# A change to a kernel

A Trainium2 kernel in raw Bass. Each change is traced through the code before it is run; then its result is given, and at the end why.

## The inputs

From the reference program:

~~~python
kernel_name = 'mk_flamingo_gated_d1_seqx_r4_0e168e'
~~~

The reference program's inputs, by name, type and shape:

~~~text
x: float32 [4, 1024, 256]
ctx_1024: float32 [4, 77, 256]
mask_BxS2_if1: int32 [4, 77]
g_xattn: float32 [1]
g_ffn: float32 [1]
L0_xattn_Wq: float32 [256, 256]
L0_xattn_Wk: float32 [256, 256]
L0_xattn_Wv: float32 [256, 256]
L0_xattn_Wo: float32 [256, 256]
L0_ffn_Wr: float32 [48, 256]
L0_ffn_W1: float32 [48, 4, 256, 256]
L0_ffn_b1: float32 [48, 4, 256]
L0_ffn_W2: float32 [48, 4, 256, 64]
L0_ffn_b2: float32 [48, 4, 64]
~~~

## The kernel

This version passes the check below. Parts that the changes do not touch are left out, as marked.

~~~python
from contextlib import ExitStack
import concourse.bass as bass
from concourse import mybir
F32 = mybir.dt.float32
BF16 = mybir.dt.bfloat16
I32 = mybir.dt.int32
U32 = mybir.dt.uint32
ALU = mybir.AluOpType
ACT = mybir.ActivationFunctionType
AX = mybir.AxisListType
one = bass.ds
P = 128
B, N, D = 4, 1024, 256
NK = 77
H, DK = 16, 16
DV = DK + 1
E, S, M, KO = 48, 4, 256, 64
KC = D // P
TOK = B * N
NT = TOK // P
# ... lines 21 to 23 left out
FLAT = HH * NK
ROWS = 32
RG = P // ROWS
HR = ROWS // DK
WIDE = KC * HR * NK
PV_AT, LG_AT = WIDE, 512 - P
CH = 124
NCH = -(-FLAT // CH)
# ... lines 32 to 37 left out
NG = NT // LT
# ... lines 39 to 44 left out
W = 12
# ... lines 46 to 48 left out
XG = 8
# ... lines 50 to 53 left out
TLAG, SLAG, DLAG, OLAG, GLAG = 1, 2, 3, 4, 5
SETS = NT // 8
# ... lines 56 to 59 left out
EARLY_WARM, CTX_WARM, STEP_WARM = 10, 2, 6
JUMP = 6
ISSUES = 43
STATS_AT = {2: (1,), 3: (2, 3), 4: (4, 5), 5: (6,), 6: (7,)}
FIRST = 6
FOLD = 1 + 2 * SORT
# ... lines 66 to 83 stand in the diff
    n = min(CH, FLAT - a)
    return a, n, a // NK, (a + n - 1) // NK - a // NK + 1
def behind(e, piece):
    return ISSUES * ((S + 1) * (e - W) + piece) // ((S + 1) * (E - W)) + 1
def there(k, lag):
    return not isinstance(k, int) or 0 <= k - lag < NT
def past(t, back):
    return not isinstance(t, int) or t >= back
def apart(eng, s, value):
    value = value if isinstance(value, int) else eng.to_reg(value)
    eng.wait_ge(s["ready"], 1)
# ... lines 95 to 98 left out
def build(nc, x, ctx_in, mask, g_xattn, g_ffn, Wq, Wk, Wv, Wo, Wr, W1, b1, W2, b2, out):
    normed = nc.dram_tensor("normed", [TOK, D], F32, kind="Internal").ap()
    table = nc.dram_tensor("table", [E * NL * CAP, 2], F32, kind="Internal").ap()
    idtab = nc.dram_tensor("idtab", [E * NL * CAP, 1], U32, kind="Internal").ap()
    out_rows = out.rearrange("b n d -> (b n) d")
    with ExitStack() as ctx:
        def sb(name, shape, dt=F32):
# ... lines 106 to 113 stand in the diff
        s = {n: ctx.enter_context(nc.semaphore(n)) for n in names}
        x_in = [ctx.enter_context(nc.semaphore(f"x_in{i}")) for i in range(2 * B + 2)]
        x2_stored = [ctx.enter_context(nc.semaphore(f"x2_stored{i}")) for i in range(2)]
        w_in = [ctx.enter_context(nc.semaphore(f"w_in{i}")) for i in range(W)]
# ... lines 118 to 120 left out
        xall = sb("xall", [P, NT, D])
        proj = sb("proj", [P, 4 * KC * D + B * KC * NCH * 3 * DV])
        wq, wk, wv, wo = (proj[:, i * KC * D:(i + 1) * KC * D].rearrange("p (k n) -> p k n", k=KC) for i in range(4))
        keyroom = sb("keyroom", [P, 4928])
        kblk = keyroom[:, 0:B * KC * HR * NK].rearrange("p (a f) -> p a f", a=B * KC)
        vblk = proj[0:CH, 4 * KC * D:].rearrange("p (b q w) -> p b q w", b=B, q=KC * NCH)
        wrT = sb("wrT", [P, KC, E])
        b1T = sb("b1T", [P, E * S, 2])
        mask_col = sb("mask_col", [NK, B], I32)
        keep_col = sb("keep_col", [NK, B])
        causal = sb("causal", [P, NK], BF16)
        ident = sb("ident", [P, P])
# ... lines 133 to 136 left out
        gate_in = sb("gate_in", [P, 2])
        filler = sb("filler", [1, 4])
        gate = sb("gate", [P, 2])
        xn = sb("xn", [P, 2, D])
        xT = sb("xT", [P, 2, KC, P])
        qT = sb("qT", [P, 2, KC, P])
        prob = sb("prob", [P, 2, H * NK])
        probT = sb("probT", [P, 2, KC * NCH, P])
        early_t, early_p = probT[:].rearrange("p a q t -> p (a q t)"), prob[:].rearrange("p a f -> p (a f)")
        ctx_sb = early_t[0:NK, 0:B * D].rearrange("p (b d) -> p b d", b=B)
        ctxT = early_t[:, B * D:B * D + KC * B * NK].rearrange("p (c n) -> p c n", c=KC)
        lists = sb("lists", [LP, 2, NG, CAP])
        lval, ids = lists[:, 0], lists[:, 1].bitcast(U32)
        early_l = lists[0:NK].rearrange("p a g c -> p (a g c)")
        vaug = early_l[:, 0:B * H * DV].rearrange("p (b h d) -> p b h d", b=B, h=H)
        b1_sb = early_p[0:2 * E, B * H * DV:B * H * DV + 2 * M].rearrange("p (a m) -> p a m", a=2)
        wr_sb = early_p[0:E, B * H * DV + 2 * M:B * H * DV + 2 * M + D]
        shifted = early_l[:, B * H * DV:B * H * DV + 2 * CH + NK]
        b2_at = B * H * DV + 2 * M + D + 2 * CH + NK
        b2_sb = early_p[0:E, b2_at:b2_at + D]
        after = B * D + KC * B * NK
        kept_ctxT = early_t[:, after:after + KC * B * NK].rearrange("p (c n) -> p c n", c=KC)
        top = sb("top", [P, 2, H])
        den = sb("den", [P, 2, H])
        o_sb = sb("o_sb", [P, 2, D])
        oT = sb("oT", [P, 2, KC, P])
        x2 = sb("x2", [P, 2, D])
        x2T = sb("x2T", [P, 2, KC, P])
        ln1 = [sb(f"ln1_{n}", [P, *w]) for n, w in (("st", (SETS, 6)), ("mv", (NT, 2)), ("var", (NT, 1)),
                                                    ("rstd", (NT, 2)))]
        mask_row, keep_row, scratch, kept_of = (
            t[0:NK].rearrange(how)[:, 0:B * NK].rearrange("p (b k) -> p b k", b=B)
# ... lines 169 to 174 stand in the diff
        ln2 = [sb(f"ln2_{n}", [P, 2, w]) for n, w in (("st", 6), ("mv", 2), ("var", 1), ("rstd", 2))]
        logit = sb("logit", [LP, GB * GT * P])
        work = sb("work", [LP, 3, GT * P])
# ... lines 178 to 182 left out
        w1 = [sb(f"w1_{i}", [P, S, KC, M])[:] for i in range(KEPT)]
        w2 = [sb(f"w2_{i}", [P, S, 2, KO])[:] for i in range(KEPT)]
        W1S, W2S = S * KC * M, S * 2 * KO
# ... lines 186 to 192 left out
        b2T = sb("b2T", [P, S // 2, E])
# ... lines 194 to 203 left out
        both = sb("both", [LP, E])
# ... lines 205 to 228 left out
        tab = prob[0:LP].rearrange("p a f -> p (a f)")[:, 0:NG * CAP * 2].rearrange("p (l c w) -> p l c w", l=NG, w=2)
        xpairs = xall[:].rearrange("p (n u) d -> p n u d", u=2)
        xt_ps, q_psum = bank[2][:, 0:D], bank[2][:, D:2 * D]
        ot_ps, y_psum = bank[3][:, 0:D], bank[3][:, D:2 * D]
# ... lines 233 to 238 stand in the diff
        block = ctx.enter_context(nc.Block())
        @block.sync
        def _(sp):
            def load_x(b, u, j=0, n=4):
                at = u * HALF + j * P
                sp.dma_start(xpairs[:, 4 * b + j:4 * b + j + n, u, :],
                             x[b, at:at + n * P, :].rearrange("(j p) d -> p j d", p=P)).then_inc(x_in[2 * b + u + (2 * B if n < 4 and not j else 0)], 16)
            def load_w1(e, *slices):
                for sl in slices or range(S):
# ... lines 248 to 254 left out
            def load_proj(dst, src, sem):
                sp.dma_start(dst, src.rearrange("(k p) n -> p k n", p=P)).then_inc(s[sem], 16)
            sp.dma_start(ctx_sb, ctx_in.rearrange("b k d -> k b d")).then_inc(s["ctx_in"], 16)
            load_proj(wv, Wv, "wv_in")
# ... lines 259 to 266 stand in the diff
                load_x(i // 2, i % 2)
            for e in range(KEPT):
                load_w1(e)
# ... lines 270 to 295 left out
            for e in range(W, E):
# ... lines 297 to 300 left out
                sp.wait_ge(s["issued"], behind(e, S))
# ... lines 302 to 305 left out
        def _(pool):
            made = [0]
            def make(ins):
                made[0] += 1
                ins.then_inc(s["consts"], 1)
                pool.wait_ge(s["consts"], made[0])
            def affine(t, compare, fill, base, pattern, channel):
                make(pool.affine_select(out=t, in_=t, compare_op=compare, fill=fill, base=base, pattern=pattern,
                                        channel_multiplier=channel))
            make(pool.memset(ident[:], 0.0))
            affine(ident[:], ALU.not_equal, 1.0, 0, [[-1, P]], 1)
            make(pool.memset(shifted, 0.0))
# ... lines 318 to 323 stand in the diff
            make(pool.memset(minus_half[:], -0.5))
            make(pool.memset(logit[:], 0.0))
            for i, (n, by) in enumerate((("filed", 4), ("taken", 1), ("ready", 1))):
                pool.memset(filler[:, i:i + 1], 0.0).then_inc(s[n], by)
            make(pool.tensor_copy(ident16[:], ident[:]))
            make(pool.memset(zeros, 0.0))
# ... lines 330 to 335 stand in the diff
            for t in (both, lim, wz, counts, cuts, run):
                make(pool.memset(t[:], 0.0))
            make(pool.memset(unit[:], 1.0))
            make(pool.tensor_copy(both[0:E], ident[0:E, 0:E]))
            make(pool.tensor_copy(both[G2:LP], ident[0:E, 0:E]))
            make(pool.tensor_copy(both16[:], both[:]))
            assert made[0] == C_READY
            def rstd(n, i, w, ln, ready, last, mid, done):
                _, mv, var, to = ln
                pool.wait_ge(s[ready], last)
                pool.tensor_scalar(var[:, i:i + w, :], mv[:, i:i + w, 1:2], EPS, None, ALU.add).then_inc(s[mid], 1)
# ... lines 347 to 355 stand in the diff
                                 ).then_inc(s["filed"], 1)
                pool.tensor_scalar(ids_by_step[:, q:q + 1, :], i8[:, v:v + 1].rearrange("p a r w -> p a (r w)"),
                                   listbase[:, q // LT:q // LT + 1], None, ALU.add).then_inc(s["filed"], 1)
            def first_rstd(g):
                rstd(g, SETS * g, SETS, ln1, "aggr1", SETS * g + SETS, "var1", "rstd1")
            def subtract_top(t):
                v = t % 2
                pool.wait_ge(s["top_done"], t + 1)
                p = prob[:, v, :].rearrange("p (h k) -> p h k", h=H)
                pool.tensor_tensor(p, top[:, v, :].rearrange("p (h a) -> p h a", a=1).broadcast_to([P, H, NK]), p,
                                   ALU.subtract).then_inc(s["p_sub"], 1)
            def step(k):
                if there(k, GLAG):
                    t = k - GLAG
                    rstd(2 * t, t % 2, 1, ln2, "aggr2", t + 1, "var2", "var2")
                    pool.wait_ge(s["var2"], 2 * t + 2)
                    pool.tensor_scalar(ln2[3][:, t % 2, 1:2], ln2[1][:, t % 2, 0:1], ln2[3][:, t % 2, 0:1], -1.0, ALU.mult,
# ... lines 373 to 383 stand in the diff
                    file(k - PICK - 1, (k - PICK - 1) % 2)
            first_rstd(0)
            for k in range(NT + GLAG):
# ... lines 387 to 389 left out
            assert q + 1 == STEPS - LT
            make(pool.iota(slot_i.bitcast(I32), pattern=[[1, CAP]], base=0, channel_multiplier=0))
            make(pool.iota(base_i.bitcast(I32), pattern=[[1, CAP]], base=0, channel_multiplier=NL * CAP))
            make(pool.memset(base_f, 0.0))
            make(pool.tensor_copy(slot_f, slot_i.bitcast(I32)))
            make(pool.tensor_copy(base_f[0:E], base_i[0:E].bitcast(I32)))
# ... lines 396 to 400 left out
            pool.wait_ge(s["pt_ps"], len(GROUPS) * NT)
# ... lines 402 to 423 left out
            def scatter(e):
# ... lines 425 to 427 left out
                pool.indirect_dma_start(out_rows, bass.IndirectOffsetOnAxis(ap=meta[:, e, 0:1].bitcast(U32), axis=0),
                                        yo[:, e % 2, :], None, compute_op=ALU.add).then_inc(s["scattered"], 16)
# ... lines 430 to 459 left out
        def _(dve):
            prep = [0]
            def link(ins, more=False):
                prep[0] += 1
                ins.then_inc(s["v_prep"], 1)
                if not more:
                    dve.wait_ge(s["v_prep"], prep[0])
            def statistics(g):
                for i in range(2):
                    dve.wait_ge(x_in[g // 2 * 2 + i + (0 if g else 2 * B)], 16)
                for i in range(SETS):
                    if g:
                        dve.wait_ge(s["aggr1"], SETS * (g - 1) + i + 1)
                    dve.bn_stats(ln1[0][:, i, :], xall[:, SETS * g + i, :]).then_inc(s["stat1"], 1)
                for i in range(SETS):
                    dve.wait_ge(s["stat1"], SETS * g + i + 1)
                    dve.bn_aggr(ln1[1][:, SETS * g + i, :], ln1[0][:, i, :]).then_inc(s["aggr1"], 1)
            link(dve.memset(bank[1][:], 0.0))
            dve.wait_ge(s["p_prep"], 1)
            for c in range(KC):
                link(dve.tensor_copy(ctxT[:, c, :], score_ps[:, c, 0:B * NK]), True)
            assert prep[0] == V_CTX
            dve.wait_ge(s["mask_in"], 32)
            link(dve.tensor_scalar(keep_col[:], mask_col[:], 0.0, None, ALU.not_equal), True)
            link(dve.tensor_scalar(keep_row, mask_row, 0.0, None, ALU.not_equal))
            dve.wait_ge(s["consts"], C_EARLIER)
# ... lines 486 to 527 stand in the diff
                    i = CHUNKS[at]
                    _, rows, _, nh = chunk(i)
                    link(dve.tensor_copy(vblk[0:rows].rearrange("p b (c i) w -> p c b i w", c=KC)
                                         [:, :, :, i, 0:nh * DV], block_ps(at)), True)
# ... lines 532 to 556 left out
            def tops(t):
                v = t % 2
                dve.wait_ge(s["s_out"], t + 1)
                if t >= 2:
                    dve.wait_ge(s["p_sub"], t - 1)
                dve.tensor_reduce(top[:, v, :], prob[:, v, :].rearrange("p (h k) -> p h k", h=H), AX.X, ALU.min
                                  ).then_inc(s["top_done"], 1)
            def weighted(t):
                v = t % 2
                pv = pv_psum.rearrange("p c (h d) -> p c h d", d=DV)
                inverse = den[:, v, :].rearrange("p (c h a) -> p c h a", c=KC, a=1)
                dve.wait_ge(s["pv_ps"], KC * t + KC)
                dve.reciprocal(inverse, pv[:, :, :, DK:DV]).then_inc(s["den_done"], 1)
                dve.wait_ge(s["den_done"], t + 1)
                if t >= 2:
                    dve.wait_ge(s["oT_ps"], t - 1)
                dve.tensor_tensor(o_sb[:, v, :].rearrange("p (c h d) -> p c h d", c=KC, d=DK), pv[:, :, :, 0:DK],
                                  inverse.broadcast_to([P, KC, HH, DK]), ALU.mult).then_inc(s["o_ready"], 1)
            def first_sum(t):
                dve.wait_ge(s["y_ps"], t + 1)
                dve.scalar_tensor_tensor(out=xall[:, t:t + 1, :], in0=y_psum.rearrange("p (a d) -> p a d", a=1),
                                         scalar=gate[:, 0:1], in1=xall[:, t:t + 1, :], op0=ALU.mult,
                                         op1=ALU.add).then_inc(s["x1_ready"], 1)
            def second_stats(t):
                dve.wait_ge(s["x1_ready"], t + 1)
                dve.bn_stats(ln2[0][:, t % 2, :], xall[:, t:t + 1, :]).then_inc(s["stat2"], 1)
# ... lines 583 to 586 left out
            def fold(n=1):
                for i in range(folded[0], min(folded[0] + n, FOLDS)):
                    folded[0] += 1
                    if i < CHAIN:
# ... lines 591 to 596 left out
                        if stage == 0:
                            ins = dve.tensor_tensor(b, a if l > 1 else lval[:, 0, :], lval[:, l, ::-1], ALU.max)
                        else:
                            ins = compare(dve, a, b, 1, CAP >> stage, part)
                    elif i < CHAIN + FOLD + 1:
# ... lines 602 to 607 left out
                        elif part == 0:
                            dve.wait_ge(s["filed"], 2 * LT * 5 + 4)
                            ins = dve.tensor_tensor(b[:, 0:CAP], folds[SORT % 2], lval[:, 4, ::-1], ALU.max)
                        else:
                            dve.wait_ge(s["filed"], 2 * LT * 7 + 4)
                            ins = dve.tensor_tensor(b[:, CAP:2 * CAP], lval[:, 5, :], lval[:, 6, ::-1], ALU.max)
                    else:
# ... lines 615 to 618 left out
                        if stage == 0:
                            both_of = pairs[SORT % 2]
                            ins = dve.tensor_tensor(b, both_of[:, 0:CAP], both_of[:, CAP:2 * CAP][:, ::-1], ALU.max)
                        else:
                            ins = compare(dve, a, b, 1, CAP >> stage, part)
                    ins.then_inc(s["premerge"], 1)
            def step(k):
                q, at = k - PICK, (k - PICK) % LT
                picking, folding = k >= PICK, folded[0] < CHAIN and k > PICK + 2 * LT
# ... lines 628 to 639 stand in the diff
                        statistics(g)
                if picking:
                    take_out(q, at, 0)
# ... lines 643 to 668 left out
            def last_step(k):
# ... lines 670 to 687 left out
                if there(k, OLAG) and not there(k, DLAG):
                    second_stats(k - OLAG)
                take_out(q, at, 2)
                places_of(q, at, 2)
                if there(k, OLAG) and not there(k, DLAG):
                    second_aggr(k - OLAG)
                most_of(q, at, 3)
                if there(k, DLAG):
                    weighted(k - DLAG)
                take_out(q, at, 3)
# ... lines 698 to 704 stand in the diff
                        statistics(g)
            for k in range(NT + SLAG, NT + GLAG):
                last_step(k)
# ... lines 708 to 714 left out
            assert folded[0] == FOLDS
# ... lines 716 to 723 left out
            dve.wait_ge(s["consts"], C_MERGE)
# ... lines 725 to 770 left out
            dve.wait_ge(s["turn"], 1)
            dve.tensor_copy(slot_of[:], bank[0][:, 0:E]).then_inc(s["slots_ready"], 1)
# ... lines 773 to 776 left out
            def biased(e):
# ... lines 778 to 780 left out
                for c in range(S // 2):
                    dve.tensor_scalar(yT[:, e % 2, c, :], bank[3 - 2 * (e % 2)][:, c * P:(c + 1) * P],
                                      b2T[:, c, e:e + 1], None, ALU.add).then_inc(s["yT_sb"], 1)
# ... lines 784 to 801 left out
        def _(act):
            for dst, src, sem in (
                    (mask_row, mask.rearrange("(a b) k -> a b k", a=1).broadcast_to([NK, B, NK]), "mask_in"),
                    (mask_col[:].rearrange("p (b a) -> p b a", a=1), mask.rearrange("b (k a) -> k b a", a=1), "mask_in"),
                    (gate_in[:, 0:1], g_xattn.rearrange("(a b) -> a b", a=1).broadcast_to([P, 1]), "small_in"),
                    (gate_in[:, 1:2], g_ffn.rearrange("(a b) -> a b", a=1).broadcast_to([P, 1]), "small_in"),
                    (wr_sb, Wr, "small_in"),
                    (b1_sb, b1.rearrange("e s m -> (e s) m").rearrange("(a p) m -> p a m", a=2), "small_in"),
# ... lines 810 to 823 stand in the diff
                    act.activation(dst[:, v, :, :], src.rearrange("p (c t) -> p c t", c=KC), ACT.Copy, scale=scale
                                   ).then_inc(s[done], 1)
                def probs_out(g):
                    t, v = k - DLAG, (u + DLAG) % 2
                    q0, q1 = GROUPS[g]
                    act.wait_ge(s["pt_ps"], 3 * t + g + 1)
                    act.activation(probT[0:CH, v, q0:q1, :], bank[g % 2][0:CH, 0:P * (q1 - q0)]
                                   .rearrange("p (q t) -> p q t", t=P), ACT.Copy).then_inc(s["pt_sb"], 1)
                if there(k, SLAG):
                    t, v = k - SLAG, (u + SLAG) % 2
# ... lines 834 to 843 stand in the diff
                    probs_out(0)
                    probs_out(1)
                if there(k, GLAG):
# ... lines 847 to 851 left out
                    act.activation(x2[:, v, :], xall[:, t, :], ACT.Identity, bias=ln2[3][:, v, 1:2],
                                   scale=ln2[3][:, v, 0:1]).then_inc(s["x2_ready"], 1)
                if k < NT + SLAG and there(k, OLAG):
                    turn_out(k - OLAG, (u + OLAG) % 2, "oT_ps", ot_ps, oT, "oT_sb")
# ... lines 856 to 870 left out
                if there(k, SLAG):
                    t, v = k - SLAG, (u + SLAG) % 2
                    act.wait_ge(s["p_sub"], t + 1)
                    act.activation(prob[:, v, :], prob[:, v, :], ACT.Exp).then_inc(s["p_exp"], 1)
# ... lines 875 to 881 left out
            act.activation(tab[:, :, :, 1], vexp, ACT.Copy, scale=wz[:, 0:1]).then_inc(s["exp_done"], 1)
# ... lines 883 to 899 left out
        def _(pe):
            def warm(n, to=bank[3][:, 0:P]):
                for _ in range(n):
                    pe.matmul(to, ident[:], ident[:], start=True, stop=True)
            pe.wait_ge(s["consts"], C_IDENT)
            warm(EARLY_WARM)
            pe.wait_ge(s["ctx_in"], 16)
            pe.wait_ge(s["consts"], C_SHIFTED)
            for c in range(KC):
                for b in range(B):
                    mm = pe.transpose(score_ps[:, c, b * NK:(b + 1) * NK], ctx_sb[:, b, c * P:(c + 1) * P],
                                      ident[0:NK, 0:NK])
            mm.then_inc(s["p_prep"], 1)
# ... lines 913 to 930 stand in the diff
                for k in range(KC):
                    mm = pe.matmul(score_ps[:, 2 + c, 0:B * NK], wk[:, k, c * P:(c + 1) * P], kept_ctxT[:, k, :],
                                   start=(k == 0), stop=(k == KC - 1))
            mm.then_inc(s["p_prep"], 1)
            vheads = vaug.rearrange("p b (c h) d -> p c b h d", c=KC)
            def value_blocks(a, b):
                for at in range(a, b):
                    start, n, h0, nh = chunk(CHUNKS[at])
                    for h in range(nh):
                        first = CH - (NK * (h0 + h) - start)
                        mm = pe.matmul(block_ps(at)[:, :, :, h * DV:(h + 1) * DV], shifted[:, first:first + n],
                                       vheads[:, :, :, h0 + h, :], start=True, stop=True)
                mm.then_inc(s["p_prep"], 1)
            def turn_params():
                pe.wait_ge(s["small_in"], 80)
                for c in range(KC):
                    pe.transpose(bank[0][:, c * E:(c + 1) * E], wr_sb[:, c * P:(c + 1) * P], ident[0:E, 0:E])
                    pe.transpose(bank[0][:, (KC + c) * E:(KC + c + 1) * E], b2_sb[:, c * P:(c + 1) * P], ident[0:E, 0:E])
                for c in range(2):
                    for a in range(2):
                        mm = pe.transpose(bank[1][:, (2 * c + a) * 2 * E:(2 * c + a + 1) * 2 * E], b1_sb[:, a, c::2],
                                          ident[0:2 * E, 0:2 * E])
                mm.then_inc(s["p_prep"], 1)
            def turn(dst, src, v, done):
                for c in range(KC):
                    mm = pe.transpose(dst[:, c * P:(c + 1) * P], src[:, v, c * P:(c + 1) * P], ident[:])
                mm.then_inc(s[done], 1)
            def turn_probs(k, u, g):
                t, v = k - DLAG, (u + DLAG) % 2
                if g == 0:
                    pe.wait_ge(s["p_exp"], t + 1)
                    if past(t, 1):
                        pe.wait_ge(s["pt_sb"], 3 * t)
                elif g == 2:
                    pe.wait_ge(s["pt_sb"], 3 * t + 1)
                q0, q1 = GROUPS[g]
                for q in range(q0, q1):
                    a, n, _, _ = chunk(q % NCH)
                    a += FLAT * (q // NCH)
                    mm = pe.transpose(bank[g % 2][0:n, (q - q0) * P:(q - q0 + 1) * P], prob[:, v, a:a + n], ident[:])
                mm.then_inc(s["pt_ps"], 1)
# ... lines 972 to 976 left out
            def project(t):
                pe.wait_ge(s["oT_sb"], t + 1)
                for i in range(KC):
                    mm = pe.matmul(y_psum, oT[:, t % 2, i, :], wo[:, i, :], start=(i == 0), stop=(i == KC - 1))
                mm.then_inc(s["y_ps"], 1)
# ... lines 982 to 984 left out
            def logits(k, t):
# ... lines 986 to 989 left out
                if there(k, SLAG):
                    pe.wait_ge(s["s_out"], k - SLAG + 1)
                for i in range(KC):
                    mm = pe.matmul(lg_psum[G2 * v:G2 * v + E, :], wrT[:, i, :], x2T[:, v, i, :],
                                   start=(i == 0), stop=(i == KC - 1))
                mm.then_inc(s["lg_ps"], 1)
            def values(k, c):
                t, v = k - DLAG, (k - DLAG) % 2
                if c == 0:
                    pe.wait_ge(s["pt_sb"], 3 * t + 2)
                    if there(k, SLAG):
                        pe.wait_ge(s["s_out"], k - SLAG + 1)
                    if past(t, 1):
                        pe.wait_ge(s["o_ready"], t)
                for q in range(NCH):
                    _, n, h0, nh = chunk(q)
                    if c * NCH + q == GROUPS[2][0]:
                        pe.wait_ge(s["pt_sb"], 3 * t + 3)
                    mm = pe.matmul(pv_psum[:, c, h0 * DV:(h0 + nh) * DV], probT[0:n, v, c * NCH + q, :],
                                   vblk[0:n, t // 8, c * NCH + q, 0:nh * DV], start=(q == 0), stop=(q == NCH - 1),
                                   skip_group_check=True)
                mm.then_inc(s["pv_ps"], 1)
            def step(k, u):
                if there(k, SLAG):
                    t, v = k - SLAG, (u + SLAG) % 2
                    pe.wait_ge(s["q_sb"], t + 1)
                    if t >= 1:
                        pe.wait_ge(s["s_out"], t)
# ... lines 1018 to 1022 left out
                    for c in range(KC):
                        for g in range(RG):
                            mm = pe.matmul(score_out[:, g, c, :], qT[ROWS * g:ROWS * (g + 1), v, c, :],
                                           kblk[ROWS * g:ROWS * (g + 1), t // 8 * KC + c, :], start=(c == 0),
                                           stop=(not masked and c == KC - 1), skip_group_check=True)
                    if masked:
                        for g in range(RG):
                            mm = pe.matmul(score_ps[:, g, 0:WIDE], ident16[:], causal[:].rearrange(
# ... lines 1031 to 1045 stand in the diff
                    pe.wait_ge(s["v_prep"], V_BLOCKS)
                if k < NT + SLAG:
                    if there(k, DLAG):
                        turn_probs(k, u, 0)
                        turn_probs(k, u, 1)
# ... lines 1051 to 1063 stand in the diff
                    if there(k, GLAG):
                        turn_normed(k - GLAG)
                    if there(k, DLAG):
                        values(k, 1)
                    if there(k, GLAG):
                        logits(k, k - GLAG)
                    if there(k, OLAG):
                        project(k - OLAG)
                else:
                    if there(k, OLAG):
                        turn_sums(k - OLAG)
# ... lines 1075 to 1077 left out
                    if there(k, OLAG):
                        project(k - OLAG)
                    if there(k, DLAG):
                        turn_probs(k, u, 2)
                    turn_normed(k - GLAG)
                    if there(k, DLAG):
# ... lines 1084 to 1095 stand in the diff
                if k == DLAG + 1:
                    warm(STEP_WARM)
                step(k, k % 8)
            pe.wait_ge(s["consts"], C_MERGE)
            pe.matmul(bank[0][:, 0:E], base_f, both[:], start=True, stop=False)
            for g in range(NG):
                pe.wait_ge(s["merge"], MERGE_CUTS + g + 1)
                mm = pe.matmul(bank[0][:, 0:E], steps16[:, g, :], both16[:], start=False, stop=(g + 1 == NG))
            mm.then_inc(s["turn"], 1)
            warm(WARM)
            def turn_tokens(e):
# ... lines 1107 to 1109 left out
                for c in range(KC):
                    mm = pe.transpose(bank[2][:, D * (e % 2) + c * P:D * (e % 2) + (c + 1) * P], xg[e % XG][:, c::2],
                                      ident[:])
                mm.then_inc(s["xg_ps"], 1)
            def hidden(e, half):
# ... lines 1115 to 1119 left out
                for m in range(NM // 2 * half, NM // 2 * (half + 1)):
                    sl, c = divmod(m, 2)
                    for k in range(KC):
                        mm = pe.matmul(h_psum[e % 2][:, m, :], w1[e % W][:, sl, k, c::2], xgT[:, e % 2, k, :],
                                       start=(k == 0), stop=(k == KC - 1))
                mm.then_inc(s["h_ps"], 1)
            def output(e):
# ... lines 1127 to 1129 left out
                for pair in range(S // 2):
                    for c in range(2):
                        for half in range(2):
                            sl = 2 * pair + half
                            mm = pe.matmul(bank[3 - 2 * (e % 2)][KO * half:KO * (half + 1), pair * P:(pair + 1) * P],
                                           w2[e % W][:, sl, c, :], hT[:, e % 2, 2 * sl + c, :],
                                           start=(c == 0), stop=(c == 1))
                mm.then_inc(s["y2_ps"], 1)
            def turn_back(e):
# ... lines 1139 to 1141 left out
                for c in range(S // 2):
                    mm = pe.transpose(bank[0][:, c * P:(c + 1) * P], yT[:, e % 2, c, :], ident[:])
                mm.then_inc(s["back_ps"], 1)
# ... lines 1145 to 1174 left out
~~~

## The check

Each version is built for the chip and then run in the instruction-level simulator with its race detector on. The run must end, and the outputs must be finite and agree with the reference within bounds. A version can fail by a data race, a semaphore race, a deadlock, NaN or inf, wrong values, a read of memory that it has not written, or a refusal by the build. The simulator fills memory that was never written with NaN and refuses most reads of bytes that still belong to an earlier tile.

## Change 1, to the kernel above

~~~diff
--- before.py
+++ after.py
@@ -66,18 +66,21 @@
 CHAIN = 3 * FOLD
 FOLDS = CHAIN + 2 * FOLD + 1
 V_CTX = 1 + KC
-V_KEPT = V_CTX + 9
+V_KEPT = V_CTX + 7
 V_KEPT_CTX = V_KEPT + KC
-V_VALUES = V_KEPT_CTX + 1 + B
-V_KEYS = V_VALUES + 1 + HR
-V_PARAMS = V_KEYS + 3
-V_FIRST = V_PARAMS + 3
+V_CENTRED = V_KEPT_CTX + 1
+V_KEYS = V_CENTRED + 1 + HR
+V_VALUES = V_KEYS + 3
+V_FIRST = V_VALUES + 3
 V_BLOCKS = V_FIRST + NCH - 3
-C_IDENT, C_SHIFTED, C_EARLIER, C_HEADS, C_ALL = 2, 4, 6, 9, 14
-C_READY = C_ALL + 13
+C_IDENT, C_SHIFTED, C_EARLIER, C_MEAN, C_HEADS, C_ALL = 2, 4, 6, 7, 10, 15
+C_MASKS = C_ALL + 2
+C_READY = C_MASKS + 13
 C_MERGE = C_READY + 5
-A_GATE = 1
-A_KEYS = A_GATE + HR
+A_KEYS = HR
+A_GATE = A_KEYS + 1
+A_PARAMS = A_GATE + 3
+A_VALUES = A_PARAMS + 2
 MERGE_LIM, MERGE_SUM, MERGE_CUTS = 21, 36, 42
 def chunk(i):
     a = CH * i
@@ -106,8 +109,8 @@
             return ctx.enter_context(nc.sbuf_tensor(name, shape, dt))
         score_ps = ctx.enter_context(nc.psum_tensor("score_ps", [P, 4, 512], F32))
         bank = [ctx.enter_context(nc.psum_tensor(f"bank{i}", [P, 512], F32)) for i in range(4)]
-        names = """ready ctx_in wk_in wv_in wts_in mask_in small_in consts v_prep a_prep p_prep
-            stat1 aggr1 var1 rstd1 xn_ready xT_ps xT_sb q_ps q_sb s_ps top_done p_exp pt_ps pt_sb pv_ps den_done
+        names = """ready ctx_in wk_in wv_in wq_in wo_in mask_in small_in consts v_prep a_prep p_prep
+            stat1 aggr1 var1 rstd1 xT_ps xT_sb q_ps q_sb s_ps top_done p_exp pt_ps pt_sb pv_ps den_done
             o_ready s_out p_sub oT_ps oT_sb y_ps x1_ready stat2 aggr2 var2 rstd2 x2_ready x2T_ps x2T_sb lg_ps lg_sb
             issued eight places taken filed out_stored premerge tab_ids ids_stored merge exp_done turn table_stored slots_ready
             xg_ps xg_sb h_ps h_act y2_ps yT_sb back_ps yo_ready scattered""".split()
@@ -169,6 +172,8 @@
             for t, how in ((o_sb, "p a d -> p (a d)"), (x2, "p a d -> p (a d)"), (x2T, "p a c t -> p (a c t)"),
                            (oT, "p a c t -> p (a c t)")))
         mask_row = mask_row.bitcast(I32)
+        inverse = xT[0:NK].rearrange("p a c t -> p (a c t)")[:, 0:B * NK].rearrange("p (b k) -> p b k", b=B)
+        mean_of = qT[:, 0, 0, :]
         earlier = x2[0:NK].rearrange("p a d -> p (a d)")[:, B * NK:(B + 1) * NK]
         zeros = xn[:, 1, 0:NK]
         count, first_kept = (xn[0:NK, 0, i * B:(i + 1) * B] for i in range(2))
@@ -233,6 +238,7 @@
         pv_psum, lg_psum = score_ps[:, 0:KC, PV_AT:PV_AT + HH * DV], score_ps[:, KC, LG_AT:]
         score_out = score_ps[:, :, 0:WIDE].rearrange("p g (c x) -> p g c x", c=KC)
         h_psum = [score_ps[:, 2 * v:2 * v + 2, :].rearrange("p a (m t) -> p (a m) t", t=P) for v in range(2)]
+        value_ps = [bank[b][0:NK, 0:D] for b in range(2)] + [bank[3][0:NK, 0:D], bank[3][0:NK, D:2 * D]]
         def block_ps(at):
             _, n, _, nh = chunk(CHUNKS[at])
             return bank[(0, 1, 3, 0, 1)[at]][0:n, 0:KC * B * DV * nh].rearrange("p (c b w) -> p c b w", c=KC, b=B)
@@ -259,8 +265,8 @@
             load_proj(wk, Wk, "wk_in")
             load_x(0, 0, 0, 2)
             load_x(0, 1, 0, 2)
-            load_proj(wq, Wq, "wts_in")
-            load_proj(wo, Wo, "wts_in")
+            load_proj(wq, Wq, "wq_in")
+            load_proj(wo, Wo, "wo_in")
             load_x(0, 0, 2, 2)
             load_x(0, 1, 2, 2)
             for i in range(2, 2 * B):
@@ -318,6 +324,7 @@
             affine(shifted, ALU.not_equal, 1.0, CH, [[-1, 2 * CH + NK]], 1)
             make(pool.memset(earlier, 1.0))
             affine(earlier, ALU.is_gt, 0.0, 0, [[-1, NK]], 1)
+            make(pool.memset(mean_of, 1.0 / D))
             make(pool.memset(head_of[:], 1.0))
             affine(head_of[:], ALU.is_ge, 0.0, 0, [[-DK, HH]], 1)
             affine(head_of[:], ALU.is_ge, 0.0, DK - 1, [[DK, HH]], -1)
@@ -330,6 +337,12 @@
             make(pool.affine_select(out=causal[:], in_=zeros, compare_op=ALU.is_ge, fill=MASKED, base=0,
                                     pattern=[[-1, NK]], channel_multiplier=1))
             assert made[0] == C_ALL
+            pool.wait_ge(s["mask_in"], 32)
+            make(pool.tensor_scalar(inverse, mask_row, 0.0, None, ALU.is_equal))
+            pool.wait_ge(s["v_prep"], V_CTX + 1)
+            make(pool.tensor_tensor(kept_of, ident[0:NK, 0:NK].rearrange("p (b k) -> p b k", b=1).broadcast_to([NK, B, NK]),
+                                    keep_col[:].rearrange("p (b k) -> p b k", k=1).broadcast_to([NK, B, NK]), ALU.mult))
+            assert made[0] == C_MASKS
             make(pool.iota(listbase_i[:], pattern=[[N, B], [GT * P, GB]], base=0, channel_multiplier=0))
             make(pool.iota(listbase_i[G2:LP], pattern=[[N, B], [GT * P, GB]], base=HALF, channel_multiplier=0))
             make(pool.tensor_copy(listbase[:], listbase_i[:]))
@@ -347,9 +360,6 @@
                 pool.wait_ge(s[mid], n + 1)
                 pool.tensor_tensor(to[:, i:i + w, 0:1], var[:, i:i + w, :], minus_half[:, 0:w].rearrange(
                     "p (w a) -> p w a", a=1), ALU.pow).then_inc(s[done], 1)
-            def normalise(t, u, ln, i, to, done):
-                pool.tensor_scalar(to[:, u, :], xall[:, t, :], ln[1][:, i, 0:1], ln[3][:, i, 0:1], ALU.subtract,
-                                   ALU.mult).then_inc(s[done], 1)
             def file(q, v):
                 pool.wait_ge(s["places"], RS * q + RS)
                 pool.tensor_copy(lval_by_step[:, q:q + 1, :], m8[:, v:v + 1].rearrange("p a r w -> p a (r w)")
@@ -373,11 +383,6 @@
                                        ALU.mult).then_inc(s["rstd2"], 1)
                 if there(k, SLAG):
                     subtract_top(k - SLAG)
-                if there(k, 0):
-                    if k >= 2:
-                        pool.wait_ge(s["xT_ps"], k - 1)
-                    pool.wait_ge(s["rstd1"], k // SETS + 1)
-                    normalise(k, k % 2, ln1, k, xn, "xn_ready")
                 for g in STATS_AT.get(k, ()):
                     first_rstd(g)
                 if past(k, PICK + 1):
@@ -486,42 +491,36 @@
             def wide(t, how, **sizes):
                 return t.rearrange(how, **sizes).broadcast_to([NK, B, NK])
             link(dve.tensor_tensor(scratch, keep_row, wide(earlier, "p (b k) -> p b k", b=1), ALU.mult))
-            link(dve.tensor_scalar(keep_row, keep_row, -1.0, 1.0, ALU.mult, ALU.add), True)
             link(dve.tensor_reduce(count, scratch, AX.X, ALU.add))
             link(dve.scalar_tensor_tensor(out=first_kept, in0=count, scalar=0.0, in1=keep_col[:], op0=ALU.is_equal,
                                           op1=ALU.mult))
-            link(dve.tensor_tensor(scratch, keep_row, wide(first_kept, "p (b k) -> p b k", k=1), ALU.mult), True)
-            link(dve.tensor_tensor(kept_of, wide(ident[0:NK, 0:NK], "p (b k) -> p b k", b=1),
-                                   wide(keep_col[:], "p (b k) -> p b k", k=1), ALU.mult))
+            dve.wait_ge(s["consts"], C_MASKS)
+            link(dve.tensor_tensor(scratch, inverse, wide(first_kept, "p (b k) -> p b k", k=1), ALU.mult))
             link(dve.tensor_tensor(kept_of, kept_of, scratch, ALU.add), True)
             assert prep[0] == V_KEPT
-            statistics(0)
             dve.wait_ge(s["p_prep"], 3)
             for c in range(KC):
                 link(dve.tensor_copy(kept_ctxT[:, c, :], score_ps[:, c, 0:B * NK]), True)
             assert prep[0] == V_KEPT_CTX
-            link(dve.tensor_copy(vaug[:, :, :, DK:DV], keep_col[:].rearrange("p (b h a) -> p b h a", h=1, a=1)
-                                 .broadcast_to([NK, B, H, 1])), True)
-            for b in range(B):
-                link(dve.tensor_scalar(vaug[:, b, :, 0:DK], bank[b][0:NK, 0:D].rearrange("p (h d) -> p h d", h=H),
-                                       keep_col[:, b:b + 1], None, ALU.mult), True)
-            assert prep[0] == V_VALUES
+            statistics(0)
             dve.wait_ge(s["p_prep"], 4)
+            link(dve.tensor_tensor(wq, wq, q_psum.rearrange("p (k n) -> p k n", k=1).broadcast_to([P, KC, D]),
+                                   ALU.subtract), True)
+            assert prep[0] == V_CENTRED
             dve.wait_ge(s["consts"], C_HEADS)
             keys = kblk.rearrange("p (b c) (h k) -> p b c h k", c=KC, h=HR)
             link(dve.tensor_reduce(odd_even[:], head_of[:].rearrange("p (g h) -> p h g", h=HR), AX.X, ALU.add))
+            dve.wait_ge(s["p_prep"], 5)
             for h in range(HR):
                 link(dve.tensor_scalar(keys[:, :, 0, h, :], score_ps[:, 2, 0:B * NK].rearrange("p (b k) -> p b k", b=B),
                                        odd_even[:, h:h + 1], None, ALU.mult), True)
             assert prep[0] == V_KEYS
-            def prepare_rest():
-                dve.wait_ge(s["p_prep"], 5)
-                link(dve.tensor_copy(wrT[:], bank[0][:, 0:KC * E].rearrange("p (c e) -> p c e", c=KC)))
-                link(dve.tensor_copy(b2T[:], bank[0][:, KC * E:2 * KC * E].rearrange("p (c e) -> p c e", c=KC)))
-                link(dve.tensor_copy(b1T[:].rearrange("p n c -> p c n"),
-                                     bank[1][:, 0:2 * E * S].rearrange("p (c n) -> p c n", c=2)))
-                assert prep[0] == V_PARAMS
-                dve.wait_ge(s["a_prep"], A_GATE)
+            link(dve.tensor_copy(vaug[:, :, :, DK:DV], keep_col[:].rearrange("p (b h a) -> p b h a", h=1, a=1)
+                                 .broadcast_to([NK, B, H, 1])), True)
+            for b in range(2):
+                link(dve.tensor_scalar(vaug[:, b, :, 0:DK], value_ps[b].rearrange("p (h d) -> p h d", h=H),
+                                       keep_col[:, b:b + 1], None, ALU.mult), True)
+            assert prep[0] == V_VALUES
             def place_blocks(a, b, turned):
                 dve.wait_ge(s["p_prep"], turned)
                 for at in range(a, b):
@@ -628,12 +627,12 @@
                 if picking:
                     most_of(q, at, 0)
                 if k == DLAG:
-                    place_blocks(3, NCH, 7)
+                    place_blocks(3, NCH, 9)
                     assert prep[0] == V_BLOCKS
                 if there(k, SLAG):
                     tops(k - SLAG)
                 if k == SLAG:
-                    place_blocks(0, 3, 6)
+                    place_blocks(0, 3, 8)
                     assert prep[0] == V_FIRST
                 if k >= SLAG:
                     for g in STATS_AT.get(k, ()):
@@ -698,7 +697,7 @@
                 places_of(q, at, 3)
             for k in range(NT + SLAG):
                 if k == SLAG:
-                    prepare_rest()
+                    dve.wait_ge(s["a_prep"], A_GATE)
                 step(k)
                 if k < SLAG:
                     for g in STATS_AT.get(k, ()):
@@ -810,14 +809,29 @@
                     (b2_sb, b2.rearrange("e s k -> e (s k)"), "small_in")):
                 act.dma_start(dst, src, allow_slow_non_contiguous=True).then_inc(s[sem], 16)
             act.preload_act_table(ACT.Exp)
-            act.wait_ge(s["small_in"], 80)
-            act.activation(gate[:], gate_in[:], ACT.Tanh).then_inc(s["a_prep"], 1)
-            act.wait_ge(s["p_prep"], 4)
-            act.wait_ge(s["v_prep"], V_VALUES + 1)
+            act.wait_ge(s["xT_ps"], 1)
+            act.activation(xT[:, 0, :, :], xt_ps.rearrange("p (c t) -> p c t", c=KC), ACT.Copy).then_inc(s["xT_sb"], 1)
+            act.wait_ge(s["p_prep"], 5)
+            act.wait_ge(s["v_prep"], V_CENTRED + 1)
             keys = kblk.rearrange("p (b c) (h k) -> p b c h k", c=KC, h=HR)
             for h in range(HR):
                 act.activation(keys[:, :, 1, h, :], score_ps[:, 3, 0:B * NK].rearrange("p (b k) -> p b k", b=B),
                                ACT.Copy, scale=odd_even[:, h:h + 1]).then_inc(s["a_prep"], 1)
+            act.wait_ge(s["small_in"], 80)
+            act.activation(gate[:], gate_in[:], ACT.Tanh).then_inc(s["a_prep"], 1)
+            def place_params():
+                act.wait_ge(s["p_prep"], 6)
+                for to, src in ((wrT[:], bank[0][:, 0:KC * E].rearrange("p (c e) -> p c e", c=KC)),
+                                (b2T[:], bank[0][:, KC * E:2 * KC * E].rearrange("p (c e) -> p c e", c=KC)),
+                                (b1T[:].rearrange("p n c -> p c n"),
+                                 bank[1][:, 0:2 * E * S].rearrange("p (c n) -> p c n", c=2))):
+                    act.activation(to, src, ACT.Copy).then_inc(s["a_prep"], 1)
+            def place_values():
+                act.wait_ge(s["p_prep"], 7)
+                act.wait_ge(s["v_prep"], V_CTX + 1)
+                for b in range(2, B):
+                    act.activation(vaug[:, b, :, 0:DK], value_ps[b].rearrange("p (h d) -> p h d", h=H), ACT.Copy,
+                                   scale=keep_col[:, b:b + 1]).then_inc(s["a_prep"], 1)
             def step(k, u):
                 def turn_out(t, v, ready, src, dst, done, scale=1.0):
                     act.wait_ge(s[ready], t + 1)
@@ -834,10 +848,14 @@
                     act.wait_ge(s["s_ps"], t + 1)
                     if t >= 2:
                         act.wait_ge(s["pt_ps"], 3 * (t - 1))
-                    act.activation(prob[:, v, :].rearrange("p (c g x) -> p g c x", c=KC, g=RG), score_out, ACT.Copy
-                                   ).then_inc(s["s_out"], 1)
-                if there(k, TLAG):
+                    act.wait_ge(s["rstd1"], t // SETS + 1)
+                    act.activation(prob[:, v, :].rearrange("p (c g x) -> p g c x", c=KC, g=RG), score_out, ACT.Copy,
+                                   scale=ln1[3][:, t, 0:1]).then_inc(s["s_out"], 1)
+                if there(k, TLAG) and k > TLAG:
                     turn_out(k - TLAG, (u + TLAG) % 2, "xT_ps", xt_ps, xT, "xT_sb")
+                if k == SLAG:
+                    place_params()
+                    place_values()
                 if k >= NT + SLAG and there(k, OLAG):
                     turn_out(k - OLAG, (u + OLAG) % 2, "oT_ps", ot_ps, oT, "oT_sb")
                 if there(k, DLAG):
@@ -913,18 +931,40 @@
             warm(CTX_WARM)
             pe.wait_ge(s["v_prep"], V_CTX)
             pe.wait_ge(s["wv_in"], 16)
-            for b in range(B):
-                for k in range(KC):
-                    mm = pe.matmul(bank[b][0:NK, 0:D], ctxT[:, k, b * NK:(b + 1) * NK], wv[:, k, :],
-                                   start=(k == 0), stop=(k == KC - 1))
-            mm.then_inc(s["p_prep"], 1)
+            def values_of(a, b):
+                for i in range(a, b):
+                    for k in range(KC):
+                        mm = pe.matmul(value_ps[i], ctxT[:, k, i * NK:(i + 1) * NK], wv[:, k, :],
+                                       start=(k == 0), stop=(k == KC - 1))
+                mm.then_inc(s["p_prep"], 1)
+            def turn_x(t):
+                if t % SETS == 0:
+                    for i in range(2):
+                        pe.wait_ge(x_in[t // SETS // 2 * 2 + i + (0 if t else 2 * B)], 16)
+                for c in range(KC):
+                    mm = pe.transpose(xt_ps[:, c * P:(c + 1) * P], xall[:, t, c * P:(c + 1) * P], ident[:])
+                mm.then_inc(s["xT_ps"], 1)
+            def query(t):
+                v = t % 2
+                pe.wait_ge(s["xT_sb"], t + 1)
+                for c in range(KC):
+                    for i in range(KC):
+                        mm = pe.matmul(q_psum[:, c * P:(c + 1) * P], wq[:, i, c * P:(c + 1) * P], xT[:, v, i, :],
+                                       start=(i == 0), stop=(i == KC - 1))
+                mm.then_inc(s["q_ps"], 1)
+            values_of(0, 2)
             pe.wait_ge(s["v_prep"], V_KEPT)
             for c in range(KC):
                 for b in range(B):
                     mm = pe.matmul(score_ps[:, c, b * NK:(b + 1) * NK], ctx_sb[:, b, c * P:(c + 1) * P],
                                    kept_of[:, b, :], start=True, stop=True)
             mm.then_inc(s["p_prep"], 1)
-            warm(CTX_WARM, score_ps[:, 3, 0:P])
+            turn_x(0)
+            pe.wait_ge(s["consts"], C_MEAN)
+            pe.wait_ge(s["wq_in"], 16)
+            for k in range(KC):
+                mm = pe.matmul(q_psum, mean_of, wq[:, k, :], start=(k == 0), stop=(k == KC - 1))
+            mm.then_inc(s["p_prep"], 1)
             pe.wait_ge(s["v_prep"], V_KEPT_CTX)
             pe.wait_ge(s["wk_in"], 16)
             for c in range(KC):
@@ -1031,15 +1071,14 @@
                                 "p (h k) -> p h k", h=1).broadcast_to([P, KC * HR, NK]), start=False, stop=True,
                                 skip_group_check=True)
                     mm.then_inc(s["s_ps"], 1)
-                if k == SLAG:
-                    pe.wait_ge(s["v_prep"], V_PARAMS)
-                    value_blocks(0, 3)
-                if there(k, TLAG):
-                    t, v = k - TLAG, (u + TLAG) % 2
-                    pe.wait_ge(s["xn_ready"], t + 1)
+                if there(k, TLAG) and k > TLAG:
                     if there(k, GLAG + 1):
                         pe.wait_ge(s["x2T_sb"], k - GLAG)
-                    turn(xt_ps, xn, v, "xT_ps")
+                    turn_x(k - TLAG)
+                if k == SLAG:
+                    pe.wait_ge(s["v_prep"], V_VALUES)
+                    turn_params()
+                    values_of(2, B)
                 if k == DLAG:
                     pe.wait_ge(s["v_prep"], V_FIRST)
                     value_blocks(3, NCH)
@@ -1051,13 +1090,10 @@
                     if there(k, OLAG):
                         turn_sums(k - OLAG)
                     if there(k, TLAG):
-                        t, v = k - TLAG, (u + TLAG) % 2
-                        pe.wait_ge(s["xT_sb"], t + 1)
-                        for c in range(KC):
-                            for i in range(KC):
-                                mm = pe.matmul(q_psum[:, c * P:(c + 1) * P], wq[:, i, c * P:(c + 1) * P], xT[:, v, i, :],
-                                               start=(i == 0), stop=(i == KC - 1))
-                        mm.then_inc(s["q_ps"], 1)
+                        query(k - TLAG)
+                    if k == SLAG:
+                        pe.wait_ge(s["a_prep"], A_VALUES)
+                        value_blocks(0, 3)
                     if there(k, DLAG):
                         turn_probs(k, u, 2)
                         values(k, 0)
@@ -1084,12 +1120,12 @@
                         values(k, 0)
                         values(k, 1)
                     logits(k, k - GLAG)
-            pe.wait_ge(s["v_prep"], V_VALUES)
             for k in range(NT + GLAG):
                 if k == TLAG:
-                    pe.wait_ge(s["wts_in"], 32)
+                    pe.wait_ge(s["v_prep"], V_CENTRED)
+                if k == OLAG:
+                    pe.wait_ge(s["wo_in"], 16)
                 if k == SLAG:
-                    turn_params()
                     pe.wait_ge(s["v_prep"], V_KEYS)
                     pe.wait_ge(s["a_prep"], A_KEYS)
                     pe.wait_ge(s["consts"], C_ALL)
~~~

### Trace

1. Hunks in order.
- Constants: V_*, C_*, A_* renumbered; C_MEAN, C_MASKS, A_PARAMS, A_VALUES added.
- Names: `wts_in` split into `wq_in`, `wo_in`; `xn_ready` dropped.
- Views: `inverse` on xT, `mean_of` on qT, `value_ps` on banks 0, 1, 3, 3.
- SP: new load semaphores.
- Pool: memset of `mean_of`, makes `inverse` and `kept_of`; `normalise` removed.
- DVE: mask chain shortened, wq centred in place, values only for b=0,1, parameter copies gone, block waits 8 and 9.
- ACT: early xT copy, `place_params`, `place_values`, rstd as score scale.
- PE: `values_of`, `turn_x`, `query`, mean matmul; `turn_params` moved from before `step(SLAG)` to inside it.

2. Counts for consts. ident 1-2, shifted 3-4, earlier 5-6, mean 7, head_of 8-10, minus_half 11, logit 12, ident16 13, zeros 14, causal 15, then the two masks give 17. These equal C_MEAN, C_HEADS, C_ALL and C_MASKS.

3. Counts for v_prep. V_CTX is 3; keep_col 4, keep_row 5, scratch 6, count 7, first_kept 8, scratch 9, kept_of 10, which is V_CTX+7. Two kept_ctxT copies give 12, centring 13, odd_even and two keys 16, vaug column and two values 19, then 22 and 24. p_prep runs: transposes 1, values 2, kept 3, mean 4, keys 5, params 6, second values 7, blocks 8 and 9. a_prep is 2, 3, 6, 8. All agree with the constants.

4. Can the new Pool waits close a cycle? Pool waits `mask_in` 32 (two DMAs) and v_prep 4; DVE reaches 4 without needing more than p_prep 1. DVE then waits C_EARLIER and C_MASKS, both reached by Pool. No cycle. The operands of both Pool instructions are in SBUF, so no PSUM rule is touched.

5. Is `inverse` overwritten too soon? It covers flat columns 0..307 of xT, over slot 0. ACT writes slot 0 after xT_ps 1, which PE raises only after `pe.wait_ge(s["v_prep"], V_KEPT)`, later than the DVE read of `inverse`. That wait closes it. `mean_of` is qT slot 0; qT is first written after q_ps 1, and PE raises that behind the mean matmul in program order.

6. Centring arithmetic. The matmul of 1/D with wq over two k blocks gives the column mean on every partition; `wq - mean` applied to raw x equals wq applied to x minus its mean, and rstd multiplies each token row afterwards. The DVE instruction has one PSUM input, which is legal. Query 0 waits V_CENTRED before reading wq.

7. x waits: turn_x(0) waits x_in[8], x_in[9]; turn_x(4) waits x_in[0], x_in[1]; turn_x(8) waits x_in[2], x_in[3]. This matches `statistics`, and tiles 0..3 arrive with the first two short loads.

8. Bank 2 at the start. `turn_x(0)` fills `xt_ps = bank[2][:, 0:D]` and raises xT_ps; ACT reads that on `act.wait_ge(s["xT_ps"], 1)`. PE goes on with waits on C_MEAN and wq_in only, then writes `q_psum`, which is `bank[2][:, D:2 * D]`. No wait on xT_sb stands between. The Trainium skill's PSUM page says two engines on one bank and quadrant at once collide even at disjoint columns. So ACT reading and PE writing bank 2 are unordered; DVE's read of `q_psum` after p_prep 4 is likewise unordered with ACT's read. Whether they overlap depends on when wq arrives, so this is a possible collision.

9. The move of `turn_params`. It reads `wr_sb`, `b2_sb` and `b1_sb`, all views of `early_p`, which is prob flattened. `b1_sb` starts at B*H*DV = 4*16*17 = 1088 and ends at 1088 + 512 = 1600, partitions 0..95. prob slot 0 covers columns 0..H*NK-1 = 0..1231. So columns 1088..1231 of `b1_sb` lie in slot 0. Who first writes slot 0?

10. At k = SLAG = 2, u = 0: t = 0, v = (0+2)%2 = 0. ACT does `act.wait_ge(s["s_ps"], t + 1)`, then `rstd1`, then writes `prob[:, v, :]`, the full 1232 columns over all partitions. The t >= 2 wait does not apply.

11. PE in the same step: scores for t=0, `mm.then_inc(s["s_ps"], 1)`, then turn_x(1), then
`pe.wait_ge(s["v_prep"], V_VALUES)` and `turn_params()`. Formerly `turn_params()` stood before `step(k)`, so its reads preceded the s_ps increment that releases ACT. Now s_ps rises first.

12. Does anything else order them? V_VALUES is a DVE count from the preamble and says nothing of ACT. `small_in` 80 is met by DMAs. turn_x(1) waits only on x2T_sb when `there(k, GLAG + 1)`, false at k=2. On ACT, neither the s_ps nor the rstd1 wait implies p_prep 6; `place_params` with its p_prep 6 wait comes after the score copy. Lines 1018-1022 are left out, but they precede the scores and so cannot put the later param reads before ACT's write. The read and the write are unordered on every schedule, and the bytes overlap. If ACT gets there first, b1T receives scores in place of biases.

13. Later users of prob: Pool's `subtract_top(0)` writes slot 0 again after top_done, and ACT's Exp follows a step later; neither is tied to p_prep 6 beforehand on the printed lines. For slot 1, t=1's scores come at k=3, behind the params in PE order, so `wr_sb` and `b2_sb` above column 1231 are safe.

14. Remaining banks at k=2: ACT reads banks 0 and 1 after p_prep 6 while PE writes bank 3 with `values_of(2, B)`, a different bank. `value_blocks(0, 3)` waits A_VALUES = 8, which covers the ACT reads of banks 0, 1 and 3. ctxT lies in probT, first written after pt_ps at k=3, behind PE's read. These close.

15. Weighing. The prob slot 0 overlap between ACT's score copy and PE's b1 transposes is unordered whatever the schedule, and should be reported as a data race. The bank 2 sharing is met earlier in the run and falls under the same class. Wrong b1 values would follow only if no race were reported. The forecast is a data race.

Verdict before the run: it fails with a data race (chance of passing: 4 in 100).

### Result

The version failed with a data race.

~~~text
PsumBankConflict: PSUM bank conflict (core 0): Activation READ(bank2) and the earlier PE WRITE(bank2) both use PSUM bank 6, partitions 0-31, and nothing orders them: the earlier instruction is PE instruction #36 and engine Activation is only synchronized with PE instructions through #34.
Prior Instruction I-6423 :  PE Matmult out=[dt.float32@bank2_set+256:[[512, 128], [1, 256]]] in=[dt.float32@proj_set+256:[[4088, 128], [1, 256]], dt.float32@qT_set:[[512, 128], [1, 128]]] start_tensor_calc=False stop_tensor_calc=True tile_size=(128, 128) tile_position=(0, 0)  update:S[p_prep]++1
Current Instruction I-4663 : ACT Activation wait:S[xT_ps]>=1 out=[dt.float32@xT_set:[[512, 128], [1, 256]]] in=[dt.float32@bank2_set:[[512, 128], [1, 256]], 0, 1, 0] func=ActivationFunctionType.Copy  update:S[xT_sb]++1
~~~

## Trying a fix

Step 8 found this: the current instruction is ACT's `xt_ps` copy, waiting `xT_ps` 1; the earlier one is PE #36, the last mean matmul, while ACT knows PE through #34. PE must await `xT_sb` 1. Steps 9-12's `prob` slip needs ACT awaiting `p_prep` 6.

~~~diff
--- before.py
+++ after.py
@@ -850,4 +850,6 @@
                         act.wait_ge(s["pt_ps"], 3 * (t - 1))
                     act.wait_ge(s["rstd1"], t // SETS + 1)
+                    if k == SLAG:
+                        act.wait_ge(s["p_prep"], 6)
                     act.activation(prob[:, v, :].rearrange("p (c g x) -> p g c x", c=KC, g=RG), score_out, ACT.Copy,
                                    scale=ln1[3][:, t, 0:1]).then_inc(s["s_out"], 1)
@@ -963,4 +965,5 @@
             pe.wait_ge(s["consts"], C_MEAN)
             pe.wait_ge(s["wq_in"], 16)
+            pe.wait_ge(s["xT_sb"], 1)
             for k in range(KC):
                 mm = pe.matmul(q_psum, mean_of, wq[:, k, :], start=(k == 0), stop=(k == KC - 1))
~~~

The first wait puts ACT's read of bank 2 before the mean matmul, and so before DVE's read behind `p_prep` 4. The second puts the `b1_sb` transposes before ACT writes `prob` slot 0. ACT's early copy needs only `xT_ps`, and the params need only V_VALUES and loads, so neither wait closes a cycle. No count changes. The remaining risk is a fault on left-out lines or one that the first report hid. Chance of passing: 86 in 100.

The patched version passed the check.

The pass confirms that the patched order satisfies the check, but not that the `p_prep` 6 wait was needed, since no run tested it alone; nothing was run on a chip. It cures the reported pair and DVE's later read of bank 2. The parameter transposes need more than the try says: they also stand behind tile 0's scores, which wait on `q_sb` 1. ACT has already passed its wait on `s_ps` 1 when it meets the new wait, so this closes no cycle either. Given up are the overlap of the mean matmul with ACT's `xt_ps` copy, and that of tile 0's score copy with `turn_x(1)` and the parameter transposes. The printed lines show no other place to mend.

## Why change 1 failed

The deciding rule is that two engines must be ordered per PSUM bank and quadrant, even at disjoint columns; the Trainium skill's PSUM page states it. Before the change, the matmuls that now stand in `query` were the printed writes of `q_psum`, and PE waited on `xT_sb` before them. `turn_params()` stood before `step(k)`, ahead of the increment that releases ACT's score copy.

By that page a chip whose accesses overlap in time raises `PSUM_COLLISION` and can read wrong data; how often they overlap here is not run.

The trace in hindsight. Step 8 decided it, although the last step gave more weight to the `prob` overlap. Step 13 is false where it says "ACT's Exp follows a step later; neither is tied to p_prep 6 beforehand". `Exp` for t=0 stands in the same `step(2)`, after `place_params()`, whose `act.wait_ge(s["p_prep"], 6)` orders it; in the failing version only Pool's `subtract_top(0)` lacked that tie. In the patched version it follows the score copy, and so the new wait.

Step 5 places `inverse` over slot 0 of `xT` alone, but a slot is `KC * P` = 256 columns, so columns 256 to 307 lie in slot 1. ACT writes slot 1 only after slot 0, so that step's conclusion stands.

The second fault, steps 9 to 12, recounts correctly: `b1_sb` holds columns 1088 to 1599 and slot 0 ends at 1231. No run reported it: the failing run named only the bank 2 pair, and the next run already had both waits.

To carry over. When a preamble matmul is given the unused half of a PSUM bank, check that its write is ordered with every other engine's reads and writes of that bank in the same quadrants, not only of those columns. When reads move below the increment that releases a writer, recount the overlap of the aliased views.
